# A change to a kernel

A Trainium2 kernel in raw Bass. Each change is traced through the code before it is run; then its result is given, and at the end why.

## The inputs

From the reference program:

~~~python
kernel_name = 'mk_adaln_d1_jaxref_r8_b7d60c'
_drawn_inputs = setup_inputs
def setup_inputs(seed: int=0):
    np.random.seed(seed)
    _w = jnp.asarray
    def _L0_attn_setup():
        import jax, jax.numpy as jnp
        import numpy as np
        B, T, HID = (1, 256, 256)
        H = 16
        D = HID // H
        EPS = 1e-05
        def _layer_norm(x, eps=1e-05):
            mu = jnp.mean(x, axis=-1, keepdims=True)
            var = jnp.mean((x - mu) ** 2, axis=-1, keepdims=True)
            return (x - mu) * jax.lax.rsqrt(var + eps)
        def _feature_map(x, gamma, beta):
            return _layer_norm(x * gamma + beta)
        key = jax.random.key(seed)
        ks = jax.random.split(key, 8)
        s = HID ** (-0.5)
        return {'hidden_states': jax.random.normal(ks[0], (B, T, HID), jnp.float32), 'Wq': jax.random.normal(ks[1], (HID, HID), jnp.float32) * s, 'Wk': jax.random.normal(ks[2], (HID, HID), jnp.float32) * s, 'Wv': jax.random.normal(ks[3], (HID, HID), jnp.float32) * s, 'Wo': jax.random.normal(ks[4], (HID, HID), jnp.float32) * s, 'gamma': 1.0 + 0.1 * jax.random.normal(ks[5], (D,), jnp.float32), 'beta': 0.1 * jax.random.normal(ks[6], (D,), jnp.float32)}
    _L0_attn_in = _L0_attn_setup()
    def _L0_ffn_setup():
        import jax, jax.numpy as jnp
        import numpy as np
        DIM_IN = 256
        DIM_HIDDEN = 1024
        key = jax.random.key(seed)
        k_x, k_g, k_u, k_d = jax.random.split(key, 4)
        s_in = 1.0 / np.sqrt(DIM_IN)
        s_hid = 1.0 / np.sqrt(DIM_HIDDEN)
        x = jax.random.normal(k_x, (4, 256, DIM_IN), dtype=jnp.float32)
        w_gate = jax.random.uniform(k_g, (DIM_HIDDEN, DIM_IN), jnp.float32, -s_in, s_in)
        w_up = jax.random.uniform(k_u, (DIM_HIDDEN, DIM_IN), jnp.float32, -s_in, s_in)
        w_down = jax.random.uniform(k_d, (DIM_IN, DIM_HIDDEN), jnp.float32, -s_hid, s_hid)
        return {'x': x, 'w_gate': w_gate, 'w_up': w_up, 'w_down': w_down}
    _L0_ffn_in = _L0_ffn_setup()
    _L0_c = _w((lambda *s: np.random.randn(*s).astype(np.float32) * 0.05)(4, 256))
    _L0_wmod = _w((lambda *s: np.random.randn(*s).astype(np.float32) * 0.05)(256, 6 * 256) * 256 ** (-0.5))
    _d = {'L0_attn_hidden_states': _L0_attn_in['hidden_states'], 'L0_attn_Wq': _L0_attn_in['Wq'], 'L0_attn_Wk': _L0_attn_in['Wk'], 'L0_attn_Wv': _L0_attn_in['Wv'], 'L0_attn_Wo': _L0_attn_in['Wo'], 'L0_attn_gamma': _L0_attn_in['gamma'], 'L0_attn_beta': _L0_attn_in['beta'], 'L0_ffn_w_gate': _L0_ffn_in['w_gate'], 'L0_ffn_w_up': _L0_ffn_in['w_up'], 'L0_ffn_w_down': _L0_ffn_in['w_down'], 'L0_c': _L0_c, 'L0_wmod': _L0_wmod}
    _x0 = _d['L0_attn_hidden_states']
    _d['L0_attn_hidden_states'] = jax.random.normal(jax.random.fold_in(jax.random.key(seed), 1), (4, 1024, 256), dtype=_x0.dtype)
    del _x0
    return _d
def setup_inputs(seed=0):
    import zlib
    import numpy as np
    out = dict(_drawn_inputs(seed))
    spreads = {}
    factors = {}
    for name, (base, spread) in spreads.items():
        noise = np.random.default_rng([zlib.crc32(name.encode()), seed]).standard_normal(out[name].shape)
        drawn = base * np.exp(spread * noise) if base else spread * noise
        out[name] = jnp.asarray(drawn.astype(out[name].dtype))
    for name, factor in factors.items():
        out[name] = (out[name] * factor).astype(out[name].dtype)
    return out
~~~

## The kernel

This version passes the check below. Parts that the changes do not touch are left out, as marked.

~~~python
import numpy as np
import concourse.bass as bass
from concourse import mybir
from concourse.alu_op_type import AluOpType as ALU
P = 128
BATCH, SEQ, HID = 4, 1024, 256
HEADS, D = 16, 16
FFN = 1024
LN_EPS = 1e-5
ATT_EPS = 1e-5
KT = HID // P
TILES = BATCH * SEQ // P
TPB = SEQ // P
R = D - 1
NF = R * (R + 1) // 2
PARTS = 3
DV = D + 1
PAIRS = HEADS // 2
HALF = HEADS // 2
MT = FFN // P
ST = 4
SUPERS = TILES // ST
# ... lines 23 to 51 left out
def wait(eng, sem, count):
    if isinstance(count, int) and count <= 0:
        return
    eng.wait_ge(sem, count)
def build(nc, x, w_q, w_k, w_v_t, w_o_t, gamma, beta, w_gate_t, w_up_t, w_down_t, c_t, w_mod, const32, const16, out):
# ... lines 57 to 59 left out
    ACT = mybir.ActivationFunctionType
    AX = mybir.AxisListType
    ctx = ExitStack()
    with ctx:
        def sb(name, shape, dt=F32):
            return ctx.enter_context(nc.sbuf_tensor(name, [P] + shape, dt))
        def ps(name, shape, dt=F32):
            return ctx.enter_context(nc.psum_tensor(name, [P] + shape, dt))
        def sem(name):
            return ctx.enter_context(nc.semaphore(name))
# ... lines 70 to 99 left out
        vp = sb("vp", [2, HEADS, PARTS, DV], BF16)
        qT, kT = sb("qT", [PAIRS, P], F16), sb("kT", [PAIRS, P], F16)
        fk, fk_hi, fk_lo = sb("fk", [HEADS, P]), sb("fk_hi", [HEADS, P], F16), sb("fk_lo", [HEADS, P], F16)
        at, at_hi, at_lo = sb("at", [HEADS, P]), sb("at_hi", [HEADS, P], F16), sb("at_lo", [HEADS, P], F16)
        fq, fq_hi, fq_lo = sb("fq", [HEADS, P]), sb("fq_hi", [HEADS, P], F16), sb("fq_lo", [HEADS, P], F16)
        state = sb("state", [HEADS, DV])
        ms_r, ms = sb("ms_r", [HEADS, DV]), sb("ms", [2, PARTS, HEADS, DV], BF16)
        den, rden, o_n = sb("den", [HEADS]), sb("rden", [HEADS]), sb("o_n", [HEADS, D])
        oT_hi, oT_lo = sb("oT_hi", [KT, P], F32R), sb("oT_lo", [KT, P], F32R)
        yg = sb("yg", [HID])
        h2_hi1, h2_lo1 = sb("h2_hi1", [KT, ST * P], F32R), sb("h2_lo1", [KT, ST * P], F32R)
        h2_hi = [wvo_hi[:, :, :, :].rearrange("p i k n -> p i (k n)"), h2_hi1[:, :, :]]
        h2_lo = [wvo_lo[:, :, :, :].rearrange("p i k n -> p i (k n)"), h2_lo1[:, :, :]]
        g_hi, g_lo = wqk_hi, wqk_lo
        w_in = fq[:, :, :].rearrange("p (i k a) n -> p i k (a n)", i=4, k=KT)
        gu, bet_bc = at[:, 0, :], at[:, 1, :]
        silu_cb = at[:, HALF:HEADS, :].rearrange("p (k b) n -> p k b n", k=KT)
        gtmp = [t[:, :, :].rearrange("p h n -> p (h n)") for t in (at, fq)]
        xn2 = raw[:, 0:ST * HID].rearrange("p (i n) -> p i n", i=ST)
        h2 = raw[:, ST * HID:2 * ST * HID].rearrange("p (k n) -> p k n", k=KT)
        sg = fq[:, 0:HALF, :].rearrange("p (k i) n -> p k (i n)", k=2)
        g = fq[:, HALF:HEADS, :].rearrange("p (k i) n -> p k (i n)", k=2)
        yb = fk[:, 0:HALF, :].rearrange("p (i k) n -> p i (k n)", i=ST)
        ob = fk[:, HALF:HEADS, :].rearrange("p (i k) n -> p i (k n)", i=ST)
        big = [ps("big0", [1024]), ps("big1", [1024])]
        acc = ps("acc", [2, 512])
# ... lines 126 to 136 left out
        names = ("xn", "xT", "hT", "h_hi", "h_split", "qk", "v", "sq",
                 "ss", "ra", "rs", "ry0", "rt0", "rt1", "ry", "qn", "q_hi", "k_hi", "q_lo", "k_lo", "v1", "vr1", "v2", "v3",
                 "qTp", "kTp", "qT", "kT", "fk0p", "fk1p", "fk0", "fk1", "fkh0", "fkh1", "fkl0", "fkl1",
                 "sc0p", "sc1p", "at0", "at1", "am0", "am1", "ath0", "ath1", "atl0", "atl1",
                 "fq0p", "fq1p", "fq0", "fq1", "fqh0", "fqh1", "fql0", "fql1", "intra0", "intra1", "accp0", "accp1", "sdp", "state",
# ... lines 142 to 149 left out
        def _(sp):
# ... lines 151 to 157 left out
            for b in range(BATCH):
                sp.dma_start(xs[:, TPB * b:TPB * (b + 1), :],
                             x[SEQ * b:SEQ * (b + 1), :].rearrange("(t p) d -> p t d", p=P)).then_inc(ld_x if b else ld_x0, 16)
                if b == 0:
                    for i, w in enumerate((w_q, w_k, w_v_t, w_o_t)):
                        sp.dma_start(w_in[:, i, :, :], w.rearrange("(k p) n -> p k n", p=P)).then_inc(
                            ld_qk if i < 2 else ld_vo, 16)
                    sp.dma_start(wmod[:, :, 2 * HID:], mod[:, :, 2 * HID:]).then_inc(ld_mod2, 16)
            sp.wait_ge(pr["mods"], 2)
# ... lines 167 to 170 left out
            with sp.Fori(0, SUPERS) as t:
                sp.wait_ge(fb["ob"], t + 1)
                sp.dma_start(out[bass.ds(t * ST * P, ST * P), :].rearrange("(t p) d -> p t d", p=P),
                             ob[:, :, :]).then_inc(fb["stored"], 16)
            sp.wait_ge(fb["stored"], 16 * SUPERS)
        def split_product(out_ap, a_hi, a_lo, b_hi, b_lo, ktiles, first=True, last=True):
            mm = None
            for k in range(ktiles):
                for i, (a, b) in enumerate(((a_hi, b_hi), (a_lo, b_hi), (a_hi, b_lo))):
                    mm = nc.tensor.matmul(out_ap, a(k), b(k), start=first and k == 0 and i == 0,
                                          stop=last and k == ktiles - 1 and i == 2, skip_group_check=True)
            return mm
        @block.tensor
        def _(pe):
            def modulations(params):
                for j, param in params:
                    for k in range(KT):
                        for i in range(KT):
                            o = (j * KT + k) * BATCH
                            mm = nc.tensor.matmul(big[0][:, o:o + BATCH],
                                                  wmod[:, i, param * HID + k * P:param * HID + (k + 1) * P],
                                                  silu_c[:, i, :], start=i == 0, stop=i == KT - 1)
                mm.then_inc(pr["mods"], 1)
# ... lines 194 to 206 left out
            def gate_rows():
# ... lines 208 to 210 left out
                for j, param in enumerate((2, 5)):
                    for b in range(BATCH):
                        dst = (big[1][:, b * HID:(b + 1) * HID] if j == 0 else
                               acc[:, b // 2, (b % 2) * HID:(b % 2 + 1) * HID])
                        for i in range(KT):
                            mm = nc.tensor.matmul(dst, silu_cb[:, i, b, :], wmod[:, i, param * HID:(param + 1) * HID],
                                                  start=i == 0, stop=i == KT - 1)
                    mm.then_inc(pr["gates"], 1)
            def x_transpose(n):
                pe.wait_ge(s["xn"], n + 1)
                for k in range(KT):
                    mm = nc.tensor.transpose(c0[:, k * P:(k + 1) * P], xn[:, k * P:(k + 1) * P], ident)
                mm.then_inc(s["xT"], 1)
            def project_qk(n):
                pe.wait_ge(s["h_hi"], n + 1)
                pe.wait_ge(s["h_split"], n + 1)
                nc.tensor.matmul(c0[:, :], bias_sel[:, :], bias_rows[:, :], start=True, stop=False, skip_group_check=True)
                split_product(c0[:, :], lambda k: h_hi[:, k, :], lambda k: h_lo[:, k, :],
                              lambda k: wqk_hi[:, k, :], lambda k: wqk_lo[:, k, :], KT, first=False).then_inc(s["qk"], 1)
            def project_v(n):
                pe.wait_ge(s["state"], n + 1)
                split_product(c2[:, 0:HID], lambda k: h_hi[:, k, :], lambda k: h_lo[:, k, :],
                              lambda k: wvo_hi[:, 0, k, :], lambda k: wvo_lo[:, 0, k, :], KT).then_inc(s["v"], 1)
            def by_parts(out_ap, hi, lo, parts, start, stop):
                for i, (a, p) in enumerate(((hi, 0), (hi, 1), (hi, 2), (lo, 0), (lo, 1))):
                    mm = nc.tensor.matmul(out_ap, a, parts(p), start=start and i == 0, stop=stop and i == 4,
                                          skip_group_check=True)
                return mm
            def o_transpose(n):
                pe.wait_ge(s["o_n"], n + 1)
                for k in range(KT):
                    mm = nc.tensor.transpose(acc[:, 0, k * P:(k + 1) * P],
                                             o_n[:, :, :].rearrange("p h d -> p (h d)")[:, k * P:(k + 1) * P], ident)
                mm.then_inc(s["oTp"], 1)
            def o_project(n):
                pe.wait_ge(s["oT_hi"], n + 1)
                pe.wait_ge(s["oT_lo"], n + 1)
                split_product(c1[:, 0:HID], lambda k: oT_hi[:, k, :], lambda k: oT_lo[:, k, :],
                              lambda k: wvo_hi[:, 1, k, :], lambda k: wvo_lo[:, 1, k, :], KT).then_inc(s["y"], 1)
            def slot(h):
                return (h % 2) * (HALF // 2) + h // 2
            def inside(n, b, i):
                pe.wait_ge(s["v3"], n + 1)
                pe.wait_ge(s[f"ath{i}"], n + 1)
                pe.wait_ge(s[f"atl{i}"], n + 1)
                for h in range(HALF):
                    a, c = i * HALF + slot(h), i * HALF + h
                    mm = by_parts(acc_h[:, c, :], at_hi[:, a, :], at_lo[:, a, :], lambda p: vp[:, b, c, p, :],
                                  c == 0, False)
                mm.then_inc(s[f"intra{i}"], 1)
            def before(n, b, i):
                pe.wait_ge(s["ms3"], n + 1)
                pe.wait_ge(s[f"fqh{i}"], n + 1)
                pe.wait_ge(s[f"fql{i}"], n + 1)
                for h in range(HALF):
                    a, c = i * HALF + slot(h), i * HALF + h
                    mm = by_parts(acc_h[:, c, :], fq_hi[:, a, :], fq_lo[:, a, :], lambda p: ms[:, b, p, c, :], False, True)
                mm.then_inc(s[f"accp{i}"], 1)
            def state_part(n, b):
                pe.wait_ge(s["v3"], n + 1)
                pe.wait_ge(s["msr"], n + 1)
                for i in range(2):
                    pe.wait_ge(s[f"fkh{i}"], n + 1)
                    pe.wait_ge(s[f"fkl{i}"], n + 1)
                    for h in range(i * HALF, (i + 1) * HALF):
                        mm = by_parts(c2_h[:, h, :], fk_hi[:, h, :], fk_lo[:, h, :], lambda p: vp[:, b, h, p, :], True, True)
                mm.then_inc(s["sdp"], 1)
            def key_features(n, i):
                wait(pe, s[f"fqh{i}"], n)
                for j in range(PAIRS // 2):
                    mm = nc.tensor.matmul(big[i][:, j * 2 * P:(j + 1) * 2 * P], kT[:, i * PAIRS // 2 + j, :], uk,
                                          start=True, stop=True)
                mm.then_inc(s[f"fk{i}p"], 1)
            def scores(n, i):
                pe.wait_ge(s[f"fkh{i}"], n + 1)
                for h in range(HALF):
                    j, e = i * PAIRS // 2 + h // 2, 64 * (h % 2)
                    mm = nc.tensor.matmul(big[i][:, slot(h) * P:(slot(h) + 1) * P], kT[e:e + 64, j, :],
                                          qT[e:e + 64, j, :], start=True, stop=True)
                mm.then_inc(s[f"sc{i}p"], 1)
            def query_features(n, i):
                pe.wait_ge(s[f"at{i}"], n + 1)
                for e in range(2):
                    mm = nc.tensor.matmul(big[i][:, e * 512:(e + 1) * 512], uq[64 * e:64 * e + 64, :],
                                          qT[64 * e:64 * e + 64, i * PAIRS // 2:(i + 1) * PAIRS // 2, :],
                                          start=True, stop=True)
                mm.then_inc(s[f"fq{i}p"], 1)
            def step(n, b, front, back, back2):
                wait(pe, s["yg"], n - 2)
                for c, x16, part, done in ((c0, q16, "q_lo", "qTp"), (c1, k16, "k_lo", "kTp")):
                    pe.wait_ge(s[part], n + 1)
                    for j in range(PAIRS):
                        mm = nc.tensor.transpose(c[:, :].bitcast(F16)[:, j * P:(j + 1) * P],
                                                 x16[:, :, :, :].rearrange("p h r d -> p (h r d)")[:, j * P:(j + 1) * P],
                                                 ident16)
                    mm.then_inc(s[done], 1)
                if isinstance(n, int) and n == 0:
                    pe.wait_ge(pr["g1"], 1)
                    pe.wait_ge(pr["modt"], 4)
                if back2:
                    o_transpose(n - 2)
                project_v(n)
                pe.wait_ge(s["kT"], n + 1)
                key_features(n, 0)
                pe.wait_ge(s["qT"], n + 1)
                if front:
                    x_transpose(n + 1)
                else:
                    h2_transpose(0)
                if back:
                    wait(pe, s["oT_lo"], n - 1)
                    inside(n - 1, 1 - b, 0)
                key_features(n, 1)
                if back2:
                    o_project(n - 2)
                if front:
                    project_qk(n + 1)
                if back:
                    inside(n - 1, 1 - b, 1)
                scores(n, 0)
                pe.wait_ge(s["vr1"], n + 1)
                nc.tensor.matmul(c2[:, 0:HEADS * DV], mix, state[:, :, :].rearrange("p h d -> p (h d)"),
                                 start=True, stop=True).then_inc(s["msp"], 1)
                scores(n, 1)
                if back:
                    before(n - 1, 1 - b, 0)
                query_features(n, 0)
                if back:
                    before(n - 1, 1 - b, 1)
                query_features(n, 1)
                if front:
                    state_part(n, b)
            wg = [w[:, 0, :].rearrange("p (k n) -> p k n", k=KT) for w in (wf_hi, wf_lo)]
            wu = [w[:, 1, :].rearrange("p (k n) -> p k n", k=KT) for w in (wf_hi, wf_lo)]
            wd = [w[:, 2, :].rearrange("p (m n) -> p m n", m=MT) for w in (wf_hi, wf_lo)]
            def h2_transpose(t):
                pe.wait_ge(fb["xn2"], t + 1)
                first = isinstance(t, int) and t == 0
                for k, c in enumerate((c0, c0 if first else c1)):
                    if first and k == 1:
                        pe.wait_ge(fb["h2"], 1)
                    for i in range(ST):
                        mm = nc.tensor.transpose(c[:, i * P:(i + 1) * P], xn2[:, i, k * P:(k + 1) * P], ident)
                    mm.then_inc(fb["hTp"], 1)
            def gate_up(t, m, buf):
                b = big[m % 2]
                if isinstance(t, int) and t == 0:
                    wait(pe, fb["g"], m - 1)
                else:
                    pe.wait_ge(fb["g"], t * MT + m - 1)
                cols = slice(m * P, (m + 1) * P)
                for w, o, done in ((wg, 0, "gate"), (wu, 512, "up")):
                    split_product(b[:, o:o + 512], lambda k: w[0][:, k, cols], lambda k: w[1][:, k, cols],
                                  lambda k: h2_hi[buf][:, k, :], lambda k: h2_lo[buf][:, k, :], KT).then_inc(fb[done], 1)
            def down(t, m):
                pe.wait_ge(fb["ghi"], t * MT + m + 1)
                pe.wait_ge(fb["glo"], t * MT + m + 1)
                if m == 0:
                    wait(pe, fb["yb"], t)
                for i in range(ST):
                    tok = slice(i * P, (i + 1) * P)
                    mm = split_product(acc[:, i // 2, (i % 2) * HID:(i % 2 + 1) * HID],
                                       lambda k: g_hi[:, m % 2, tok], lambda k: g_lo[:, m % 2, tok],
                                       lambda k: wd[0][:, m, :], lambda k: wd[1][:, m, :], 1,
                                       first=m == 0 and i % 2 == 0, last=m == MT - 1)
                if m == MT - 1:
                    mm.then_inc(fb["down"], 1)
                return mm
            def super_tile(t, buf, last):
                pe.wait_ge(fb["h2hi"], t + 1)
                pe.wait_ge(fb["h2lo"], t + 1)
                for m in range(MT):
                    gate_up(t, m, buf)
                    if m > 0:
                        down(t, m - 1)
                    else:
                        down(t - 1, MT - 1)
                    if m == 3 and not last:
                        h2_transpose(t + 1)
            x_transpose(0)
            pe.wait_ge(pr["wqkhi"], 1)
            pe.wait_ge(pr["wqklo"], 1)
            pe.wait_ge(pr["rows"], 3)
            pe.wait_ge(pr["sel"], 1)
            project_qk(0)
            pe.wait_ge(pr["modt"], 2)
            pe.wait_ge(ld_mod2, 16)
# ... lines 398 to 428 left out
            for m in range(3, MT):
                gate_up(0, m, 1)
                down(0, m - 1)
                if m == 3:
                    pe.wait_ge(s["yg"], TILES)
                    h2_transpose(1)
            with pe.Fori(0, SUPERS // 2 - 1) as u:
                super_tile(u * 2 + 1, 0, False)
# ... lines 437 to 440 left out
        def _(act):
            act.wait_ge(ld_small, 80)
            nc.scalar.activation(silu_c[:, :, :], silu_c[:, :, :], ACT.Silu).then_inc(pr["siluc"], 1)
            act.preload_act_table(ACT.Sqrt)
            def roots(time, first, last):
                act.wait_ge(nr["ae"], time)
                nc.scalar.activation(nb[:, first:last], na[:, first:last], ACT.Sqrt).then_inc(nr["s"], 1)
            def modulate(n):
                act.wait_ge(s["xT"], n + 1)
                wait(act, s["h_split"], n)
                for k in range(KT):
                    a = nc.scalar.activation(hT[:, k, :], c0[:, k * P:(k + 1) * P], ACT.Identity,
                                             scale=modt[:, 0, k, bass.ds(n, 1)], bias=modt[:, 1, k, bass.ds(n, 1)])
                a.then_inc(s["hT"], 1)
            def head_squares(n):
                act.wait_ge(s["qk"], n + 1)
                wait(act, s["q_lo"], n)
                wait(act, s["k_lo"], n)
                nc.scalar.activation(sq[:, :, :].rearrange("p h d -> p (h d)"), c0[:, :], ACT.Square).then_inc(s["sq"], 1)
            def head_roots(n):
                act.wait_ge(s["ra"], n + 1)
                wait(act, s["ry0"], n)
                nc.scalar.activation(rs[:, :], ra[:, :], ACT.Sqrt).then_inc(s["rs"], 1)
            def o_hi(n):
                act.wait_ge(s["oTp"], n + 1)
                wait(act, s["y"], n)
                nc.scalar.activation(oT_hi[:, :, :].rearrange("p k n -> p (k n)"), acc[:, 0, 0:HID],
                                     ACT.Copy).then_inc(s["oT_hi"], 1)
            def flat(t, i, w=P):
                return t[:, i * HALF:(i + 1) * HALF, 0:w]
            def key_features(n, i):
                src = big[i][:, :].rearrange("p (h n) -> p h n", h=HALF)[:, :, 0:NF]
                act.wait_ge(s[f"fk{i}p"], n + 1)
                wait(act, s[f"fkl{i}"], n)
                nc.scalar.activation(flat(fk, i, NF), src, ACT.Square).then_inc(s[f"fk{i}"], 1)
                wait(act, s["sdp"], n)
                nc.scalar.activation(flat(fk_hi, i, NF), src, ACT.Square).then_inc(s[f"fkh{i}"], 1)
            def query_features(n, i):
                src = big[i][:, :].rearrange("p (h n) -> p h n", h=HALF)
                act.wait_ge(s[f"fq{i}p"], n + 1)
                wait(act, s[f"fql{i}"], n)
                nc.scalar.activation(flat(fq, i), src, ACT.Square).then_inc(s[f"fq{i}"], 1)
                wait(act, s[f"accp{i}"], n)
                nc.scalar.activation(flat(fq_hi, i), src, ACT.Square).then_inc(s[f"fqh{i}"], 1)
            def weights(n, i):
                act.wait_ge(s[f"sc{i}p"], n + 1)
                if isinstance(n, int) and n == 0:
                    act.wait_ge(pr["gfin"], 1)
                wait(act, s[f"atl{i}"], n)
                nc.scalar.activation(flat(at, i), big[i][:, :].rearrange("p (h n) -> p h n", h=HALF),
                                     ACT.Square).then_inc(s[f"at{i}"], 1)
            def weights_hi(n, i):
                act.wait_ge(s[f"am{i}"], n + 1)
                wait(act, s[f"intra{i}"], n)
                nc.scalar.activation(flat(at_hi, i), flat(at, i), ACT.Copy).then_inc(s[f"ath{i}"], 1)
            def modulate2(t):
                wait(act, fb["h2lo"], t)
                first = isinstance(t, int) and t == 0
                for k, c in enumerate((c0, c0 if first else c1)):
                    act.wait_ge(fb["hTp"], t * 2 + k + 1)
                    nc.scalar.activation(h2[:, k, :], c[:, :], ACT.Identity, scale=modt[:, 2, k, bass.ds(t * ST, 1)],
                                         bias=modt[:, 3, k, bass.ds(t * ST, 1)]).then_inc(fb["h2"], 1)
            def silu(t, m):
                act.wait_ge(fb["gate"], t * MT + m + 1)
                if isinstance(t, int) and t == 0:
                    wait(act, fb["g"], m - 1)
                else:
                    act.wait_ge(fb["g"], t * MT + m - 1)
                nc.scalar.activation(sg[:, m % 2, :], big[m % 2][:, 0:512], ACT.Silu).then_inc(fb["sg"], 1)
            def super_tile(t, last):
                for m in range(MT):
                    silu(t, m)
                    if m == 3 and not last:
                        modulate2(t + 1)
            def step(n, b, front, back, back2):
                act.wait_ge(s["kTp"], n + 1)
                nc.scalar.activation(kT[:, :, :].rearrange("p j n -> p (j n)"), c1[:, :].bitcast(F16),
                                     ACT.Copy).then_inc(s["kT"], 1)
                if back2:
                    o_hi(n - 2)
                act.wait_ge(s["v"], n + 1)
                wait(act, s["intra1"], n - 1)
                wait(act, s["sdp"], n - 1)
                nc.scalar.activation(vp[:, b, :, 0, 0:D], c2[:, 0:HID].rearrange("p (h d) -> p h d", d=D),
                                     ACT.Copy).then_inc(s["v1"], 1)
                if front:
                    modulate(n + 1)
                else:
                    modulate2(0)
                key_features(n, 0)
                key_features(n, 1)
                if front:
                    head_squares(n + 1)
                weights(n, 0)
                if front:
                    head_roots(n + 1)
                weights(n, 1)
                query_features(n, 0)
                query_features(n, 1)
                if not front:
                    o_hi(n - 1)
                weights_hi(n, 0)
                weights_hi(n, 1)
            roots(1, 0, TPB)
            act.wait_ge(pr["wqk"], 1)
            nc.scalar.activation(wqk_hi[:, :, :].rearrange("p k n -> p (k n)"), big[1][:, :], ACT.Copy).then_inc(pr["wqkhi"], 1)
            act.wait_ge(ld_vo, 32)
            nc.scalar.activation(wvo_hi[:, :, :, :], w_in[:, 2:4, :, :], ACT.Copy).then_inc(pr["wvohi"], 1)
            act.wait_ge(pr["modt"], 2)
            modulate(0)
            head_squares(0)
            head_roots(0)
            act.wait_ge(pr["wvolo"], 1)
            for j in range(2):
                if j == 1:
                    roots(2, TPB, TILES)
                act.wait_ge(pr["gates"], j + 1)
                src = big[1][:, :] if j == 0 else acc[:, :, :].rearrange("p a n -> p (a n)")
                nc.scalar.activation(gtmp[1][:, j * BATCH * HID:(j + 1) * BATCH * HID], src, ACT.Abs).then_inc(pr["gabs"], 1)
            for n in range(4):
                step(n, n % 2, True, n > 0, n > 1)
                if n < 3:
                    act.wait_ge(ld_ffn, 16 * (n + 1))
                    nc.scalar.activation(wf_hi[:, n, :], raw, ACT.Copy).then_inc(fb["wfh"], 1)
            with act.Fori(2, TILES // 2 - 1) as u:
                step(u * 2, 0, True, True, True)
                step(u * 2 + 1, 1, True, True, True)
            step(TILES - 2, 0, True, True, True)
            roots(3, 0, TILES - ST)
            step(TILES - 1, 1, False, True, True)
            act.preload_act_table(ACT.Silu)
            act.wait_ge(s["fql0"], TILES)
            silu(0, 0)
            silu(0, 1)
            o_hi(TILES - 1)
            silu(0, 2)
            silu(0, 3)
            modulate2(1)
            silu(0, 4)
            act.preload_act_table(ACT.Sqrt)
            roots(4, TILES - ST, TILES)
            act.preload_act_table(ACT.Silu)
            for m in range(5, MT):
                silu(0, m)
            with act.Fori(0, SUPERS // 2 - 1) as u:
                super_tile(u * 2 + 1, False)
                super_tile(u * 2 + 2, False)
            super_tile(SUPERS - 1, True)
        @block.vector
        def _(dve):
            tt, ts, cp = nc.vector.tensor_tensor, nc.vector.tensor_scalar, nc.vector.tensor_copy
            nc.vector.memset(vp[:, :, :, :, :], 0.0).then_inc(pr["vp0"], 1)
            nc.vector.memset(bias_rows[:, :], 0.0).then_inc(pr["rows0"], 1)
            nc.vector.memset(bias_sel[:, :], 0.0).then_inc(pr["sel0"], 1)
            nc.vector.memset(keep[:, :], 1.0).then_inc(pr["keep0"], 1)
            nc.vector.memset(state[:, :, :], 0.0).then_inc(s["state"], 1)
            dve.wait_ge(pr["keep0"], 1)
            nc.vector.memset(vp[:, :, :, 0, D:DV], 1.0).then_inc(pr["vp"], 1)
            for r in range(3):
                a = nc.vector.memset(bias_sel[32 * r:32 * r + 1, :], 1.0)
            a.then_inc(pr["sel"], 1)
            nc.vector.memset(keep[:, 0:TILES:TPB], 0.0).then_inc(pr["keep"], 1)
            nc.vector.memset(fk_hi[:, :, NF:P], 0.0)
            nc.vector.memset(fk_lo[:, :, NF:P], 0.0).then_inc(pr["fkpad"], 1)
            dve.wait_ge(ld_small, 80)
            ts(gu, helmert, gam[:, 0:1], None, ALU.mult).then_inc(pr["gu"], 1)
            ts(bet_bc, ident, 0.0, bet[:, 0:1], ALU.mult, ALU.add).then_inc(pr["betbc"], 1)
            dve.wait_ge(pr["bias"], 1)
            b_full = acc[:, 0, 0:P]
            cp(bias_p[:, 0, :], b_full).then_inc(pr["bp1"], 1)
            dve.wait_ge(pr["bp1"], 1)
            tt(bias_r[:, :], b_full, bias_p[:, 0, :], ALU.subtract).then_inc(pr["br1"], 1)
            dve.wait_ge(pr["br1"], 1)
            cp(bias_p[:, 1, :], bias_r[:, :]).then_inc(pr["bp2"], 1)
# ... lines 615 to 622 left out
            def stats(first, last):
                for t in range(first, last):
                    nc.vector.bn_stats(bn[:, t, :], xs[:, t, :]).then_inc(pr["bn"], 1)
            def modulation_rows(first, last):
                dve.wait_ge(pr["mods"], last // 2)
                for j in range(first, last):
                    src = big[0][:, j * KT * BATCH:(j + 1) * KT * BATCH].rearrange("p (k b) -> p k b", k=KT)
                    for k in range(KT):
                        a = ts(modt[:, j, k, :].rearrange("p (b t) -> p b t", b=BATCH),
                               src[:, k, :].unsqueeze(2).broadcast_to([P, BATCH, TPB]), 1.0 if j % 2 == 0 else 0.0, None,
                               ALU.add)
                    a.then_inc(pr["modt"], 1)
            def norms(time, first, last):
                m_e, v_e, m_o, v_o = (bn[:, first:last, i] for i in (1, 2, 4, 5))
                a, b, d, mu, r = (x[:, first:last] for x in (na, nb, nd, mean, rstd))
                tt(d, m_e, m_o, ALU.add).then_inc(nr["m"], 1)
                dve.wait_ge(nr["m"], time)
                ts(mu, d, 0.5, None, ALU.mult).then_inc(nr["mean"], 1)
                tt(a, v_e, v_o, ALU.add).then_inc(nr["v"], 1)
                dve.wait_ge(nr["mean"], time)
                tt(d, m_e, m_o, ALU.subtract).then_inc(nr["d"], 1)
                dve.wait_ge(nr["d"], time)
                nc.vector.scalar_tensor_tensor(r, d, 0.25, d, ALU.mult, ALU.mult).then_inc(nr["d2"], 1)
                dve.wait_ge(nr["v"], time)
                dve.wait_ge(nr["d2"], time)
                nc.vector.scalar_tensor_tensor(d, a, 1.0 / HID, r, ALU.mult, ALU.add).then_inc(nr["a"], 1)
                dve.wait_ge(nr["a"], time)
                ts(a, d, LN_EPS, None, ALU.add).then_inc(nr["ae"], 1)
                dve.wait_ge(nr["s"], time)
                nc.vector.reciprocal(d, b).then_inc(nr["y"], 1)
                dve.wait_ge(nr["y"], time)
                nc.vector.scalar_tensor_tensor(b, d, -0.5, d, ALU.mult, ALU.mult).then_inc(nr["t"], 1)
                dve.wait_ge(nr["t"], time)
                tt(r, b, a, ALU.mult).then_inc(nr["u"], 1)
                dve.wait_ge(nr["u"], time)
                nc.vector.scalar_tensor_tensor(r, r, 1.5, d, ALU.add, ALU.mult).then_inc(nr["r"], 1)
                dve.wait_ge(nr["r"], time)
            def row(n):
                return xs[:, bass.ds(n, 1), :].rearrange("p a d -> p (a d)")
            def layer_norm(n):
                wait(dve, s["xT"], n)
                ts(xn[:, :], row(n), mean[:, bass.ds(n, 1)], rstd[:, bass.ds(n, 1)],
                   ALU.subtract, ALU.mult).then_inc(s["xn"], 1)
            def split_h(n):
                dve.wait_ge(s["hT"], n + 1)
                wait(dve, s["v"], n)
                cp(h_hi[:, :, :], hT[:, :, :]).then_inc(s["h_hi"], 1)
                dve.wait_ge(s["h_hi"], n + 1)
                tt(h_lo[:, :, :], hT[:, :, :], h_hi[:, :, :].bitcast(F32), ALU.subtract).then_inc(s["h_split"], 1)
            def head_sums(n):
                dve.wait_ge(s["sq"], n + 1)
                nc.vector.tensor_reduce(rt[:, :], sq[:, :, :], axis=AX.X, op=ALU.add).then_inc(s["ss"], 1)
                dve.wait_ge(s["ss"], n + 1)
                ts(ra[:, :], rt[:, :], 1.0 / D, LN_EPS, ALU.mult, ALU.add).then_inc(s["ra"], 1)
            def head_norms(n, ms_of=None, b=0):
                part = [ms[:, b, i, :, :].rearrange("p h d -> p (h d)") for i in range(PARTS)]
                rest = ms_r[:, :, :].rearrange("p h d -> p (h d)")
                m = ms_of
                if n is not None:
                    dve.wait_ge(s["rs"], n + 1)
                    nc.vector.reciprocal(ry[:, :], rs[:, :]).then_inc(s["ry0"], 1)
                if m is not None:
                    dve.wait_ge(s["msp"], m + 1)
                    wait(dve, s["accp1"], m - 1)
                    ts(part[0], c2[:, 0:HEADS * DV], keep[:, bass.ds(m, 1)], None, ALU.mult).then_inc(s["ms1"], 1)
                if n is not None:
                    dve.wait_ge(s["ry0"], n + 1)
                    nc.vector.scalar_tensor_tensor(rt[:, :], ry[:, :], -0.5, ry[:, :], ALU.mult,
                                                   ALU.mult).then_inc(s["rt0"], 1)
                if m is not None:
                    dve.wait_ge(s["ms1"], m + 1)
                    nc.vector.scalar_tensor_tensor(rest, c2[:, 0:HEADS * DV], keep[:, bass.ds(m, 1)], part[0],
                                                   ALU.mult, ALU.subtract).then_inc(s["msr"], 1)
                if n is not None:
                    dve.wait_ge(s["rt0"], n + 1)
                    tt(rt[:, :], rt[:, :], ra[:, :], ALU.mult).then_inc(s["rt1"], 1)
                if m is not None:
                    dve.wait_ge(s["msr"], m + 1)
                    cp(part[1], rest).then_inc(s["ms2"], 1)
                if n is not None:
                    dve.wait_ge(s["rt1"], n + 1)
                    nc.vector.scalar_tensor_tensor(rt[:, :], rt[:, :], 1.5, ry[:, :], ALU.add, ALU.mult).then_inc(s["ry"], 1)
                if m is not None:
                    dve.wait_ge(s["ms2"], m + 1)
                    tt(part[2], rest, part[1], ALU.subtract).then_inc(s["ms3"], 1)
                if n is not None:
                    dve.wait_ge(s["ry"], n + 1)
                    tt(qn[:, :, :], c0[:, :].rearrange("p (h d) -> p h d", d=D),
                       rt[:, :].unsqueeze(2).broadcast_to([P, 2 * HEADS, D]), ALU.mult).then_inc(s["qn"], 1)
                    dve.wait_ge(s["qn"], n + 1)
                    wait(dve, s["qTp"], n)
                    wait(dve, s["kTp"], n)
                    cp(q16[:, :, 0:2, :], qn[:, 0:HEADS, :].unsqueeze(2).broadcast_to([P, HEADS, 2, D])).then_inc(s["q_hi"], 1)
                    cp(k16[:, :, 0:4:2, :], qn[:, HEADS:, :].unsqueeze(2).broadcast_to([P, HEADS, 2, D])).then_inc(s["k_hi"], 1)
            def split_v(n, b):
                dve.wait_ge(s["v1"], n + 1)
                wait(dve, s["v3"], n)
                tt(v_r1[:, :, :], c2[:, 0:HID].rearrange("p (h d) -> p h d", d=D), vp[:, b, :, 0, 0:D],
                   ALU.subtract).then_inc(s["vr1"], 1)
                dve.wait_ge(s["vr1"], n + 1)
                cp(vp[:, b, :, 1, 0:D], v_r1[:, :, :]).then_inc(s["v2"], 1)
            def update_state(n):
                dve.wait_ge(s["sdp"], n + 1)
                nc.vector.scalar_tensor_tensor(state[:, :, :].rearrange("p h d -> p (h d)"),
                                               state[:, :, :].rearrange("p h d -> p (h d)"), keep[:, bass.ds(n, 1)],
                                               c2[:, 0:HEADS * DV], ALU.mult, ALU.add).then_inc(s["state"], 1)
            def normalize(n):
                dve.wait_ge(s["accp1"], n + 1)
                ts(den[:, :], acc_h[:, :, D], D * ATT_EPS, None, ALU.add).then_inc(s["den"], 1)
                dve.wait_ge(s["den"], n + 1)
                nc.vector.reciprocal(rden[:, :], den[:, :]).then_inc(s["rden"], 1)
                dve.wait_ge(s["rden"], n + 1)
                tt(o_n[:, :, :], acc_h[:, :, 0:D], rden[:, :].unsqueeze(2).broadcast_to([P, HEADS, D]),
                   ALU.mult).then_inc(s["o_n"], 1)
            def o_lo(n):
                dve.wait_ge(s["oT_hi"], n + 1)
                tt(oT_lo[:, :, :].rearrange("p k n -> p (k n)"), acc[:, 0, 0:HID],
                   oT_hi[:, :, :].rearrange("p k n -> p (k n)").bitcast(F32), ALU.subtract).then_inc(s["oT_lo"], 1)
            def gate_y(n):
                dve.wait_ge(s["y"], n + 1)
                wait(dve, s["x1"], n)
                tt(yg[:, :], c1[:, 0:HID], gates[:, 0, bass.ds(n // TPB, 1), :].rearrange("p a d -> p (a d)"),
                   ALU.mult).then_inc(s["yg"], 1)
            def stats2(n):
                dve.wait_ge(s["x1"], n + 1)
                nc.vector.bn_stats(bn[:, bass.ds(n, 1), :].rearrange("p a d -> p (a d)"), row(n)).then_inc(s["bn2"], 1)
            def low(name, n, i, w=P):
                full, hi, lo = {"fk": (fk, fk_hi, fk_lo), "at": (at, at_hi, at_lo), "fq": (fq, fq_hi, fq_lo)}[name]
                hs = slice(i * HALF, (i + 1) * HALF)
                dve.wait_ge(s[f"{name}h{i}"], n + 1)
                tt(lo[:, hs, 0:w], full[:, hs, 0:w], hi[:, hs, 0:w], ALU.subtract).then_inc(s[f"{name}l{i}"], 1)
            def layer_norm2(t):
                wait(dve, fb["hTp"], t * 2)
                for i in range(ST):
                    a = ts(xn2[:, i, :], row(t * ST + i), mean[:, bass.ds(t * ST + i, 1)],
                           rstd[:, bass.ds(t * ST + i, 1)], ALU.subtract, ALU.mult)
                a.then_inc(fb["xn2"], 1)
            def split_h2(t, buf):
                dve.wait_ge(fb["h2"], t * 2 + 2)
                cp(h2_hi[buf], h2[:, :, :]).then_inc(fb["h2hi"], 1)
                dve.wait_ge(fb["h2hi"], t + 1)
                tt(h2_lo[buf], h2[:, :, :], h2_hi[buf].bitcast(F32), ALU.subtract).then_inc(fb["h2lo"], 1)
            def finish(t):
                dve.wait_ge(fb["down"], t + 1)
                wait(dve, fb["ob"], t)
                for i in range(ST):
                    a = tt(yb[:, i, :], acc[:, i // 2, (i % 2) * HID:(i % 2 + 1) * HID],
                           gates[:, 1, bass.ds(t // (TPB // ST), 1), :].rearrange("p a d -> p (a d)"), ALU.mult)
                a.then_inc(fb["yb"], 1)
            def gated(t, m):
                i = m % 2
                dve.wait_ge(fb["sg"], t * MT + m + 1)
                dve.wait_ge(fb["up"], t * MT + m + 1)
                tt(g[:, i, :], big[i][:, 512:1024], sg[:, i, :], ALU.mult).then_inc(fb["g"], 1)
                dve.wait_ge(fb["g"], t * MT + m + 1)
                cp(g_hi[:, i, :], g[:, i, :]).then_inc(fb["ghi"], 1)
                dve.wait_ge(fb["ghi"], t * MT + m + 1)
                tt(g_lo[:, i, :], g[:, i, :], g_hi[:, i, :].bitcast(F32), ALU.subtract).then_inc(fb["glo"], 1)
            def super_tile(t, buf, last):
                for m in range(MT):
                    gated(t, m)
                    if m == 0:
                        finish(t - 1)
                    if m == 1 and not last:
                        layer_norm2(t + 1)
                    if m == 4 and not last:
                        split_h2(t + 1, 1 - buf)
            def step(n, b, front, back, back2):
                dve.wait_ge(s["qTp"], n + 1)
                cp(qT[:, :, :].rearrange("p j n -> p (j n)"), c0[:, :].bitcast(F16)).then_inc(s["qT"], 1)
                if back:
                    low("at", n - 1, 1)
                if back2:
                    o_lo(n - 2)
                split_v(n, b)
                if front:
                    split_h(n + 1)
                else:
                    split_h2(0, 1)
                low("fk", n, 0, NF)
                if front:
                    head_sums(n + 1)
                if back2:
                    gate_y(n - 2)
                low("fk", n, 1, NF)
                head_norms(n + 1 if front else None, n, b)
                if back:
                    normalize(n - 1)
                if front:
                    update_state(n)
                low("fq", n, 0)
                if not front:
                    o_lo(n - 1)
                low("at", n, 0)
                if front and not (isinstance(n, int) and n == TILES - 2):
                    layer_norm(n + 2)
                if back2:
                    stats2(n - 2)
            dve.wait_ge(pr["vp"], 1)
            dve.wait_ge(pr["fkpad"], 1)
            dve.wait_ge(pr["keep"], 1)
            dve.wait_ge(ld_x0, 16)
            stats(0, TPB)
            modulation_rows(0, 2)
            dve.wait_ge(pr["bn"], TPB)
            norms(1, 0, TPB)
            layer_norm(0)
            dve.wait_ge(pr["wqkhi"], 1)
            tt(wqk_lo[:, :, :].rearrange("p k n -> p (k n)"), big[1][:, :],
               wqk_hi[:, :, :].rearrange("p k n -> p (k n)").bitcast(F32), ALU.subtract).then_inc(pr["wqklo"], 1)
            split_h(0)
            dve.wait_ge(pr["wvohi"], 1)
            tt(wvo_lo[:, :, :, :], w_in[:, 2:4, :, :], wvo_hi[:, :, :, :].bitcast(F32), ALU.subtract).then_inc(pr["wvolo"], 1)
            head_sums(0)
            head_norms(0)
            layer_norm(1)
            dve.wait_ge(ld_x, 16 * (BATCH - 1))
            stats(TPB, TILES)
            dve.wait_ge(pr["bn"], TILES)
            norms(2, TPB, TILES)
            modulation_rows(2, 4)
            for j in range(2):
                dve.wait_ge(pr["gabs"], j + 1)
                src = big[1][:, :] if j == 0 else acc[:, :, :].rearrange("p a n -> p (a n)")
                cols = slice(j * BATCH * HID, (j + 1) * BATCH * HID)
                a = ts(gtmp[0][:, cols], src, 0.0, 2.0, ALU.is_ge, ALU.mult)
            a.then_inc(pr["g1"], 1)
            b = ts(gtmp[1], gtmp[1], 0.25, None, ALU.max)
            b.then_inc(pr["g2"], 1)
            dve.wait_ge(pr["g1"], 1)
            dve.wait_ge(pr["g2"], 1)
            nc.vector.scalar_tensor_tensor(gates[:, :, :, :].rearrange("p j b n -> p (j b n)"), gtmp[0], -1.0,
                                           gtmp[1], ALU.add, ALU.mult).then_inc(pr["gfin"], 1)
            dve.wait_ge(pr["gfin"], 1)
            for n in range(4):
                step(n, n % 2, True, n > 0, n > 1)
            with dve.Fori(2, TILES // 2 - 1) as u:
                step(u * 2, 0, True, True, True)
                step(u * 2 + 1, 1, True, True, True)
            step(TILES - 2, 0, True, True, True)
            norms(3, 0, TILES - ST)
            layer_norm2(0)
            step(TILES - 1, 1, False, True, True)
            low("at", TILES - 1, 1)
            dve.wait_ge(s["fql1"], TILES)
            gate_y(TILES - 2)
            gated(0, 0)
            stats2(TILES - 2)
            gated(0, 1)
            normalize(TILES - 1)
            o_lo(TILES - 1)
            layer_norm2(1)
            gate_y(TILES - 1)
            dve.wait_ge(fb["down0"], 1)
            gated(0, 2)
            stats2(TILES - 1)
            gated(0, 3)
            gated(0, 4)
            split_h2(1, 0)
            norms(4, TILES - ST, TILES)
            for m in range(5, MT):
                gated(0, m)
            with dve.Fori(0, SUPERS // 2 - 1) as u:
                super_tile(u * 2 + 1, 0, False)
                super_tile(u * 2 + 2, 1, False)
            super_tile(SUPERS - 1, 0, True)
            finish(SUPERS - 1)
        @block.gpsimd
        def _(pool):
            nc.gpsimd.memset(tick[:, :], 0.0).then_inc(pr["tick"], 1)
            pool.wait_ge(pr["tick"], 1)
            def low_parts(n):
                pool.wait_ge(s["q_hi"], n + 1)
                nc.gpsimd.tensor_tensor(q16[:, :, 2:4, :], qn[:, 0:HEADS, :].unsqueeze(2).broadcast_to([P, HEADS, 2, D]),
                                        q16[:, :, 0:2, :], ALU.subtract).then_inc(s["q_lo"], 1)
                pool.wait_ge(s["k_hi"], n + 1)
                nc.gpsimd.tensor_tensor(k16[:, :, 1:4:2, :], qn[:, HEADS:, :].unsqueeze(2).broadcast_to([P, HEADS, 2, D]),
                                        k16[:, :, 0:4:2, :], ALU.subtract).then_inc(s["k_lo"], 1)
            def mask(n):
                for i in range(2):
                    a = at[:, i * HALF:(i + 1) * HALF, :]
                    pool.wait_ge(s[f"at{i}"], n + 1)
                    nc.gpsimd.tensor_tensor(tick[:, 2 + i:3 + i], tick[:, 0:1], tick[:, 1:2], ALU.add).then_inc(pr["tick"], 1)
                    nc.gpsimd.affine_select(out=a, in_=a, pattern=[[0, HALF], [1, P]], compare_op=ALU.is_ge, fill=0.0,
                                            base=0, channel_multiplier=-1).then_inc(s[f"am{i}"], 1)
            def residual(n):
                pool.wait_ge(s["yg"], n + 1)
                x1 = xs[:, bass.ds(n, 1), :].rearrange("p a d -> p (a d)")
                nc.gpsimd.tensor_tensor(x1, x1, yg[:, :], ALU.add).then_inc(s["x1"], 1)
            def third_v(n, b):
                pool.wait_ge(s["v2"], n + 1)
                nc.gpsimd.tensor_tensor(vp[:, b, :, 2, 0:D], v_r1[:, :, :], vp[:, b, :, 1, 0:D], ALU.subtract).then_inc(s["v3"], 1)
            def low_fq1(n):
                pool.wait_ge(s["fqh1"], n + 1)
                hs = slice(HALF, HEADS)
                nc.gpsimd.tensor_tensor(fq_lo[:, hs, :], fq[:, hs, :], fq_hi[:, hs, :], ALU.subtract).then_inc(s["fql1"], 1)
            def step(n, b, front, back, back2):
                third_v(n, b)
                mask(n)
                if back2:
                    residual(n - 2)
                if front:
                    low_parts(n + 1)
                low_fq1(n)
# ... lines 927 to 940 left out
            def finish(t):
                pool.wait_ge(fb["yb"], t + 1)
                wait(pool, fb["stored"], t * 16)
                nc.gpsimd.tensor_tensor(ob[:, :, :], xs[:, bass.ds(t * ST, ST), :], yb[:, :, :], ALU.add).then_inc(fb["ob"], 1)
            finish(0)
            with pool.Fori(1, SUPERS) as t:
                finish(t)
def kernel(L0_attn_hidden_states, L0_attn_Wq, L0_attn_Wk, L0_attn_Wv, L0_attn_Wo, L0_attn_gamma, L0_attn_beta,
# ... lines 949 to 953 left out
    arrays = {
# ... lines 955 to 959 left out
        "in_gamma": _np.tile(_np.asarray(L0_attn_gamma), P // D).reshape(P, 1),
        "in_beta": _np.tile(_np.asarray(L0_attn_beta), P // D).reshape(P, 1),
# ... lines 962 to 971 left out
    args = [nc.dram_tensor(k, a.shape, mybir.dt.from_np(a.dtype), kind="ExternalInput").ap() for k, a in arrays.items()]
    out = nc.dram_tensor("out", (BATCH * SEQ, HID), mybir.dt.float32, kind="ExternalOutput").ap()
# ... lines 974 to 977 left out
~~~

## The check

Each version is built for the chip and then run in the instruction-level simulator with its race detector on. The run must end, and the outputs must be finite and agree with the reference within bounds. A version can fail by a data race, a semaphore race, a deadlock, NaN or inf, wrong values, a read of memory that it has not written, or a refusal by the build. The simulator fills memory that was never written with NaN and refuses most reads of bytes that still belong to an earlier tile.

## Change 1, to the kernel above

~~~diff
--- before.py
+++ after.py
@@ -304,34 +304,35 @@
                                                  x16[:, :, :, :].rearrange("p h r d -> p (h r d)")[:, j * P:(j + 1) * P],
                                                  ident16)
                     mm.then_inc(s[done], 1)
+                if front:
+                    pe.wait_ge(s["qT"], n + 1)
+                    x_transpose(n + 1)
                 if isinstance(n, int) and n == 0:
                     pe.wait_ge(pr["g1"], 1)
                     pe.wait_ge(pr["modt"], 4)
                 if back2:
                     o_transpose(n - 2)
-                project_v(n)
                 pe.wait_ge(s["kT"], n + 1)
                 key_features(n, 0)
-                pe.wait_ge(s["qT"], n + 1)
+                project_v(n)
+                key_features(n, 1)
                 if front:
-                    x_transpose(n + 1)
-                else:
-                    h2_transpose(0)
+                    project_qk(n + 1)
                 if back:
                     wait(pe, s["oT_lo"], n - 1)
                     inside(n - 1, 1 - b, 0)
-                key_features(n, 1)
                 if back2:
                     o_project(n - 2)
-                if front:
-                    project_qk(n + 1)
                 if back:
                     inside(n - 1, 1 - b, 1)
+                pe.wait_ge(s["qT"], n + 1)
                 scores(n, 0)
                 pe.wait_ge(s["vr1"], n + 1)
                 nc.tensor.matmul(c2[:, 0:HEADS * DV], mix, state[:, :, :].rearrange("p h d -> p (h d)"),
                                  start=True, stop=True).then_inc(s["msp"], 1)
                 scores(n, 1)
+                if not front:
+                    h2_transpose(0)
                 if back:
                     before(n - 1, 1 - b, 0)
                 query_features(n, 0)
@@ -516,18 +517,16 @@
                 act.wait_ge(s["kTp"], n + 1)
                 nc.scalar.activation(kT[:, :, :].rearrange("p j n -> p (j n)"), c1[:, :].bitcast(F16),
                                      ACT.Copy).then_inc(s["kT"], 1)
+                if front:
+                    modulate(n + 1)
                 if back2:
                     o_hi(n - 2)
+                key_features(n, 0)
                 act.wait_ge(s["v"], n + 1)
                 wait(act, s["intra1"], n - 1)
                 wait(act, s["sdp"], n - 1)
                 nc.scalar.activation(vp[:, b, :, 0, 0:D], c2[:, 0:HID].rearrange("p (h d) -> p h d", d=D),
                                      ACT.Copy).then_inc(s["v1"], 1)
-                if front:
-                    modulate(n + 1)
-                else:
-                    modulate2(0)
-                key_features(n, 0)
                 key_features(n, 1)
                 if front:
                     head_squares(n + 1)
@@ -535,6 +534,9 @@
                 if front:
                     head_roots(n + 1)
                 weights(n, 1)
+                if not front:
+                    roots(3, 0, TILES - ST)
+                    modulate2(0)
                 query_features(n, 0)
                 query_features(n, 1)
                 if not front:
@@ -566,7 +568,6 @@
                 step(u * 2, 0, True, True, True)
                 step(u * 2 + 1, 1, True, True, True)
             step(TILES - 2, 0, True, True, True)
-            roots(3, 0, TILES - ST)
             step(TILES - 1, 1, False, True, True)
             act.preload_act_table(ACT.Silu)
             act.wait_ge(s["fql0"], TILES)
@@ -794,12 +795,10 @@
                     low("at", n - 1, 1)
                 if back2:
                     o_lo(n - 2)
-                split_v(n, b)
                 if front:
                     split_h(n + 1)
-                else:
-                    split_h2(0, 1)
                 low("fk", n, 0, NF)
+                split_v(n, b)
                 if front:
                     head_sums(n + 1)
                 if back2:
@@ -810,6 +809,10 @@
                     normalize(n - 1)
                 if front:
                     update_state(n)
+                else:
+                    norms(3, 0, TILES - ST)
+                    layer_norm2(0)
+                    split_h2(0, 1)
                 low("fq", n, 0)
                 if not front:
                     o_lo(n - 1)
@@ -860,8 +863,6 @@
                 step(u * 2, 0, True, True, True)
                 step(u * 2 + 1, 1, True, True, True)
             step(TILES - 2, 0, True, True, True)
-            norms(3, 0, TILES - ST)
-            layer_norm2(0)
             step(TILES - 1, 1, False, True, True)
             low("at", TILES - 1, 1)
             dve.wait_ge(s["fql1"], TILES)
~~~

### Trace

1. Hunks in order.
- PE `step`: `x_transpose(n + 1)` moves up behind `qT`. `project_v` goes after `key_features(n, 0)`, and `project_qk` before `inside(…, 0)`. The `qT` wait for the other paths goes before `scores(n, 0)`. `h2_transpose(0)` moves after `scores(n, 1)`. Touched: c0, c1, c2, big, acc.
- ACT `step`: `modulate(n+1)` comes first and `key_features(n, 0)` precedes the `v1` copy. In the last step `roots(3)` and `modulate2(0)` follow `weights(n, 1)`.
- ACT outside `step`: `roots(3)` is removed.
- DVE `step`: `split_h` comes before `low("fk", n, 0)` and `split_v`. When not front, `norms(3)`, `layer_norm2(0)` and `split_h2(0, 1)` run after `normalize(n - 1)`.
- DVE outside `step`: `norms(3)` and `layer_norm2(0)` are removed.

2. Does the early x transpose hit c0 while it is read? At step n it waits `qT` ≥ n+1, incremented by the DVE copy out of c0. The older c0 read by `qn` is behind `q_lo` ≥ n+1. ACT's `modulate` waits `xT`. `project_qk(n+1)` waits `h_split` ≥ n+2, behind `hT`, so ACT's c0 read has ended. Ordered.

3. Can `split_h(n+1)` overwrite h_hi before `project_v(n)` has read it? `wait(dve, s["v"], n)`, with argument n+1, requires `v` ≥ n+1, which is this `project_v(n)`. That matmul group needs only `state` ≥ n+1 and the preceding `key_features(n, 0)`, which waits `kT` and `fqh0` ≥ n. Neither depends on the new DVE position.

4. Is c2 safe with `split_v` later? ACT copies after `v` ≥ n+1, DVE subtracts after `v1` ≥ n+1, and PE's mix matmul waits `vr1` ≥ n+1. Both readers finish first.

5. Trip n=0: `x_transpose(1)` needs `xn` ≥ 2, supplied by `layer_norm(1)` in the DVE prologue, and `qT` ≥ 1, which follows `gfin` there. `gate_rows` is partly left out, and so is its call in the PE prologue; these moves do not alter either. PE's transpose uses c0 only, and `g1` is still waited before `key_features` uses big.

6. Middle trip n=10: `modulate(11)` waits `xT` ≥ 12, which needs `xn` ≥ 12 from `layer_norm(11)` at the end of DVE step 9. `inside(9, …, 0)` waits `oT_lo` ≥ 9. ACT's `o_hi(8)` and DVE's `o_lo(8)` depend on `o_transpose(8)`, which comes earlier on PE. DVE's `normalize(9)` waits `accp1` ≥ 10, reached by `before(9, …, 1)` after both scores, with nothing from the end of DVE step 10 needed in between. Front steps progress.

7. Last trip n = TILES-1 = 31, front false. PE's printed order is `scores(n, 1)`, then `if not front: h2_transpose(0)`, then `before(n - 1, 1 - b, 0)`, `query_features(n, 0)`, `before(n - 1, 1 - b, 1)`. The first line of `h2_transpose(0)` is `pe.wait_ge(fb["xn2"], t + 1)`, so PE waits for `xn2` ≥ 1. Who supplies it?

8. Only `layer_norm2` has `a.then_inc(fb["xn2"], 1)`. Its call ahead of the last step is removed. The first remaining call is inside DVE step 31, in the `else` after `if back: normalize(n - 1)`.

9. Can DVE reach that call? `normalize(30)` begins with `dve.wait_ge(s["accp1"], n + 1)`, which is `accp1` ≥ 31. Each `before(m, …, 1)` adds one, for m = 0, 1, …; after PE step 30 the count is 30 (m = 0..29). The 31st comes from `before(30, …, 1)` in PE step 31, behind `h2_transpose(0)` in PE's instruction stream. PE's waits are in program order, so the blocked wait holds back the later matmuls.

10. Does another path release it? ACT at step 31 passes `weights(31, 1)` and enters `roots(3)`, waiting `nr["ae"]` ≥ 3. That comes from DVE's `norms(3, …)`, also behind `normalize(30)`. Pool increments neither `accp1` nor `xn2`. The PE calls of the final steps are among lines left out, but ACT and DVE call `step(TILES - 1, 1, False, True, True)`, and the PE step with front false has the order of step 7 whatever surrounds it.

11. The cycle: PE awaits `xn2` from DVE, and DVE awaits `accp1` from PE. ACT also stalls on DVE. It does not depend on timing. The front steps before it showed no unordered access in steps 2 to 6. Forecast: the kernel stops in its last attention step with a deadlock.

Verdict before the run: it deadlocks (chance of passing: 2 in 100).

### Result

The version deadlocked.

~~~text
DeadlockException: Deadlock detected!
simulate(): machine quiescent with 36 timeline(s) still parked — deadlock:
  core 0 I-2571: parked on SemWait { wait: SyncWait { sync_type: semaphore, id: 230, ant_name: Some("f_xn2"), wait_mode: sem_ge_imm, wait_value: Some(1), wait_reg: None }, receive_overhead_ns: 29 }
  core 0 I-4296: parked on SemWait { wait: SyncWait { sync_type: semaphore, id: 147, ant_name: Some("nr_ae"), wait_mode: sem_ge_imm, wait_value: Some(3), wait_reg: None }, receive_overhead_ns: 8 }
[cut]
~~~

## Trying a fix

Steps 7 to 11 found this cycle. `f_xn2` parked at 1 is PE in `h2_transpose(0)`; `nr_ae` parked at 3 is ACT in `roots(3)`. The repair must let `before(30, ..., 1)` raise `accp1` to 31 ahead of the `xn2` wait. PE's placement alone needs changing.

~~~diff
--- before.py
+++ after.py
@@ -332,6 +332,4 @@
                                  start=True, stop=True).then_inc(s["msp"], 1)
                 scores(n, 1)
-                if not front:
-                    h2_transpose(0)
                 if back:
                     before(n - 1, 1 - b, 0)
@@ -339,4 +337,6 @@
                 if back:
                     before(n - 1, 1 - b, 1)
+                if not front:
+                    h2_transpose(0)
                 query_features(n, 1)
                 if front:
~~~

PE now raises `accp1` to 31 first, so `normalize(30)`, `norms(3)`, `roots(3)` and `layer_norm2(0)` can follow. `query_features(31, 0)` needs only `at0`, raised before `roots(3)`. ACT's `modulate2(0)` supplies the `h2` count between the two c0 transposes, and c0's last reader is behind `qT`. The left-out PE tail could still hide an ordering fault, but likely depends only on counts that remain supplied. Chance of passing: 89 in 100.

The patched version passed the check.

The run confirms that the last step now gets past both waits and that the check found no race behind them; it does not test the two halves of the reordering alone, and the patched version was not run on a chip. The patch cures the fault. It gives up starting `h2_transpose(0)` right after `scores(n, 1)`. By the code, moving DVE's `else` block ahead of `normalize(n - 1)` would also break the cycle, so the try's sentence that the repair must let `accp1` rise to 31 ahead of the `xn2` wait is too strong: that is one way to break it.

## Why change 1 failed

The rule comes from the code: a wait holds back everything later on its engine, and here both missing increments lay behind such waits. Before the change, `norms(3, …)` and `layer_norm2(0)` stood ahead of the last DVE step, so PE's wait for `xn2` depended on nothing that PE had still to issue. A chip would hang too. The Trainium skill's page on debugging hangs names an unsatisfiable set of semaphore waits as a cause (not run).

The trace in hindsight. The forecast was right. Steps 7 to 9 decided it; recounted, they hold. Step 10's side branch, ACT waiting in `roots(3)`, is the second printed entry. DVE's wait for `accp1` is not among the printed entries; it follows from the code, and the patch that only moves `h2_transpose(0)` behind `before(n - 1, 1 - b, 1)` bears it out. The words "needs only" in step 3 are too narrow: PE also has to pass the waits ahead of `project_v(n)`, such as `qT` ≥ n+1, `xn` ≥ n+2 and, in `o_transpose(n - 2)`, `o_n` ≥ n-1. DVE raises the first at the start of step n and the other two before that step, so the conclusion of step 3 stands. The statements in step 10 about PE's final calls and about what Pool increments rested in part on left-out lines; the message confirms that PE reached `h2_transpose(0)` unsatisfied. The deadlock did not by itself prove the orderings of steps 2 to 6 free of races. The patched version keeps those orderings and passed with the race detector on, which supports them.

To carry over. When a producer or its consumer moves past a wait, list the waits that now stand ahead of the producer on its engine. Check that no increment they need is queued, directly or through another engine, behind the consumer's wait for that producer. A peeled last iteration needs its own check, because its order differs from that of the loop.
